# A change to a kernel

A Trainium2 kernel in raw Bass. Each change is traced through the code before it is run; then its result is given, and at the end why.

## The inputs

From the reference program:

~~~python
kernel_name = 'mk_xattn_ffn_d2_seqx_r4_a936d3'
~~~

The reference program's inputs, by name, type and shape:

~~~text
x: float32 [8, 256, 512]
ctx_2048: float32 [8, 256, 512]
mask_Bx1x2048_fk1: float32 [8, 1, 512]
mask_BxSx4224_bf0: bool [8, 256, 1056]
L0_xattn_Wq: float32 [256, 256]
L0_xattn_bq: float32 [256]
L0_xattn_Wk: float32 [256, 256]
L0_xattn_bk: float32 [256]
L0_xattn_Wv: float32 [256, 256]
L0_xattn_bv: float32 [256]
L0_ffn_weight1: bfloat16 [1408, 512]
L0_ffn_weight2: bfloat16 [1408, 512]
L0_ffn_weight3: bfloat16 [512, 1408]
L1_xattn_wq: float32 [512, 512]
L1_xattn_wk: float32 [512, 512]
L1_xattn_wv: float32 [512, 512]
L1_xattn_wo: float32 [512, 512]
L1_ffn_w1: float32 [1408, 512]
L1_ffn_w2: float32 [1408, 512]
L1_ffn_w3: float32 [512, 1408]
~~~

## The kernel

This version passes the check below. Parts that the changes do not touch are left out, as marked.

~~~python
from contextlib import ExitStack
import concourse.bass as bass
from concourse import mybir
F32 = mybir.dt.float32
BF16 = mybir.dt.bfloat16
FP16 = mybir.dt.float16
ALU = mybir.AluOpType
ACT = mybir.ActivationFunctionType
AX = mybir.AxisListType
P = 128
B = 8
S = 256
D = 512
F = 1408
DK = D // P
SK = S // P
FK = F // P
HEADS = 16
HD = S // HEADS
G = 4
NG = HEADS // G
LN_EPS = 1e-5
NEG = 1.0e6
Q_PART = [0, 0, 0, 1, 1, 2]
K_PART = [0, 1, 2, 0, 1, 0]
MASK_ROW = len(Q_PART) * HD
MASK_ROWS = 9
MAX_ROW = MASK_ROW + MASK_ROWS
STACK = MAX_ROW + 3
# ... lines 30 to 33 left out
QB = 64
# ... lines 35 to 38 left out
XS = 1024.0
HS = 64.0
def wait(eng, sem, value):
    if isinstance(value, int) and value <= 0:
        return
    eng.wait_ge(sem, value)
class Carrier:
    def __init__(self, engine, junk):
        self.engine, self.junk, self.n = engine, junk, 0
# ... lines 48 to 50 left out
class Chain:
    def __init__(self, eng, sem, base=0):
        self.eng, self.sem, self.base, self.n = eng, sem, base, 0
    def __call__(self, instruction):
        instruction.then_inc(self.sem, 1)
        self.n += 1
        self.eng.wait_ge(self.sem, self.base + self.n)
def make_tools(nc, ctx):
    def sb(name, shape, dt):
        return ctx.enter_context(nc.sbuf_tensor(name, shape, dt))
    def ps(name, shape, dt=F32):
        return ctx.enter_context(nc.psum_tensor(name, shape, dt))
    def sem(name):
        return ctx.enter_context(nc.semaphore(name))
    return sb, ps, sem
def weights_block(nc, keep, dram, A):
    early = ExitStack()
    sb, ps, sem = make_tools(nc, early)
    keep["early"] = early
# ... lines 70 to 75 stand in the diff
    sb, ps, sem = make_tools(nc, scope)
    WIDE = BPP * QB
    UNIT = WIDE // 4
    UB = BPP // 4
# ... lines 80 to 98 left out
    pt = pV[:].bitcast(BF16)
# ... lines 100 to 120 left out
    w_in = [sem(f"w_in{w}") for w in range(3)]
# ... lines 122 to 151 left out
        return max(n for n, part in enumerate(PEAKS) if part[0] <= w) + 1
# ... lines 153 to 179 left out
        flat = pt[:, 0:P * job[3]]
# ... lines 181 to 301 left out
        step = Chain(dve, chain)
# ... lines 303 to 403 left out
def head_attention_block(nc, keep, dram, A):
    W = keep["weights"]
    with ExitStack() as ctx:
        ctx.enter_context(W["scope"])
        sb, ps, sem = make_tools(nc, ctx)
# ... lines 409 to 420 left out
        cx = sb("cx", [P, SK, D], F32)
# ... lines 422 to 433 left out
        Qs = sb("Qs", [STACK, NG, G, D], BF16)
# ... lines 435 to 441 left out
        nrow = [sb(f"nrow{i}", [3 * G, D], BF16) for i in range(2)]
        U = W["U"]
        rs = sb("rs", [P, DK, G], F32)
# ... lines 445 to 451 stand in the diff
        rep_two = xin[0:1, 1, 2:4]
# ... lines 453 to 458 left out
        rowq = Qs[0:B].rearrange("p g h t -> p (g h) t")[:, 0:MASK_ROWS, :]
        rowk = Ks[0:B].rearrange("p g h t -> p (g h) t")[:, 0:MASK_ROWS + 3, :]
        names = ("w_in const_ln x_in  cx_in cx_read xr_in xr_read out_done out_store ln_stat ln_var ln_rstd ln_done "
# ... lines 462 to 468 stand in the diff
        filled = [sem(f"filled{i}") for i in range(NG)]
        maxrow = [sem(f"maxrow{i}") for i in range(NG)]
        x_t = A["x"].rearrange("b (k p) d -> b p k d", p=P)
# ... lines 472 to 519 left out
        def _(sp):
# ... lines 521 to 526 left out
            for t, src in ((wq, "a0wqt"), (wk, "a0wkt"), (wv, "a0wvt")):
                sp.dma_start(t[:], A[src].rearrange("(k p) o -> p k o", p=P)).then_inc(s["w_in"], 16)
            for t, src in ((bq, "a0bq"), (bk, "a0bk")):
                sp.dma_start(t[:], A[src].rearrange("(k p) -> p k", p=P),
                             allow_slow_non_contiguous=True).then_inc(s["w_in"], 16)
            sp.dma_start(bv[:], A["a0bv"].partition_broadcast(P)).then_inc(s["w_in"], 16)
            def load_x(b):
                wait(sp, s["ln_done"], 2 * b)
# ... lines 535 to 540 stand in the diff
                sp.dma_start(mrow[:], m_row[b, 0].partition_broadcast(P)).then_inc(s["mrow_in"], 16)
            def store_parts(b, ot):
                for n, to in enumerate((dram["q"], dram["k"])):
# ... lines 544 to 624 left out
                            x = nc.tensor.transpose(turned2[:, k // 2, c:c + P], xn2[:, t, P * k:P * (k + 1)], keep["identf"][:])
# ... lines 626 to 696 left out
            def values(b, g, c):
                pe.wait_ge(s["exp_done"], 64 * b + 16 * g + 4 * c + 4)
                if c == 0:
                    wait(pe, s["av_act"], 4 * b + g)
                    pe.wait_ge(s["vt_ready"], 4 * b + g + 1)
                for j in range(G):
                    x = nc.tensor.matmul(pV[32 * j:32 * (j + 1), :], vt[:, g % 2, c, j, :], prob[:, c, j, :],
                                         start=(c == 0), stop=(c == DK - 1))
                x.then_inc(s["av_pe"], 1)
# ... lines 706 to 745 left out
        def _(act):
            def q_evac(b, i, which=(0, 1)):
                for n in which:
# ... lines 749 to 751 left out
                    wait(act, s["q_pool"], 4 * b + 2 * i + n - 1)
                    nc.scalar.activation(qf[n][:], pM[:], ACT.Identity, bias=(bq4 if n == 0 else bk)[:, i:i + 1],
                                         scale=0.25 if n == 0 else 1.0).then_inc(s["q_act"], 1)
            def nm_evac(b, g):
                act.wait_ge(s["nm_pe"], 4 * b + g + 1)
                if g >= 2:
                    act.wait_ge(maxrow[g - 2], 16 * (b + 1))
# ... lines 759 to 766 stand in the diff
                    if j == 0:
                        wait(act, s["av_pe"], 16 * b + 4 * (g - 1) + c + 1)
                    nc.scalar.activation(prob[:, c, j, :], pB[(64 * b + 16 * g + 4 * c + j) % 3], ACT.Exp).then_inc(s["exp_done"], 1)
            def av_evac(b, g):
                act.wait_ge(s["av_pe"], 16 * b + 4 * g + 4)
                wait(act, s["t_pe"], 4 * b + g)
# ... lines 773 to 806 left out
        def _(pool):
# ... lines 808 to 840 left out
            def value_group(b, g):
# ... lines 842 to 847 left out
                wait(pool, s["av_pe"], 16 * b + 4 * (g - 1))
                carry()
                for c in range(DK):
                    x = nc.gpsimd.tensor_scalar(vt[:, g % 2, c, :, 0:HD],
# ... lines 852 to 857 stand in the diff
            def mask_parts(src, a, b, c):
                mask_step(copy(a, src))
                mask_step(nc.gpsimd.tensor_tensor(mr, src, a, ALU.subtract))
# ... lines 861 to 875 left out
            split(0, 0)
# ... lines 877 to 886 stand in the diff
                        value_group(b + 1, 0)
# ... lines 888 to 895 left out
        def _(dve):
# ... lines 897 to 953 left out
            def ln_apply(b):
                dve.wait_ge(s["ln_rstd"], b + 1)
                wait(dve, s["q_pe"], 4 * b - 1)
# ... lines 957 to 962 stand in the diff
                    if u == 0:
                        wait(dve, s["nmp_done"], 4 * b + g - 1)
                    nc.vector.tensor_reduce(nmx[:, g % 2, u // 4, u % 4:u % 4 + 1], pA[(64 * b + 16 * g + u) % 3], AX.X, ALU.max,
                                            negate=True).then_inc(s["max_done"], 1)
            def max_parts(b, g):
                e = 4 * b + g
                src = nmx[:, g % 2, :, :]
# ... lines 970 to 1010 left out
            for u in W["vector"](dve):
                if u == 3:
                    ln_stats(0)
                if u == 4:
                    ln_apply(0)
                    dve.wait_ge(s["w_in"], 96)
                    nc.vector.tensor_scalar(bq4[:], bq[:], 0.25, None, ALU.mult).then_inc(s["bias"], 1)
# ... lines 1018 to 1020 left out
                    ln_stats(1)
# ... lines 1022 to 1027 stand in the diff
            maxima(0, 1, 0, 12)
            def body(b, first, last, ending):
                for g in range(NG):
                    for c in range(DK):
                        nb, ng, u0, next_one = row_units(b, g, c)
                        for half in range(2):
# ... lines 1034 to 1044 left out
                            if last and half:
# ... lines 1046 to 1055 left out
                                elif (g, c) == (3, 2):
                                    dense_norm(1)
                            if g == 2 and c == 3 and not last:
# ... lines 1059 to 1064 stand in the diff
            normalise(B - 1, NG - 1)
            residual(B - 1)
def dense_block(nc, keep, dram, A, out):
    with ExitStack() as ctx:
# ... lines 1069 to 1075 stand in the diff
        st = sb("stats", [P, SK, 6], F32)
# ... lines 1077 to 1083 stand in the diff
        hid0 = sb("hid0", [P, 2, FK, S], FP16)
        hid_scale = keep["hid_scale"]
# ... lines 1086 to 1089 left out
        thr = sb("threshold", [P, 3], F32)
# ... lines 1091 to 1113 stand in the diff
        dve_did = sem("dve_did")
# ... lines 1115 to 1117 left out
        chain = sem("dve_chain")
# ... lines 1119 to 1122 left out
        tern = sem("tern")
# ... lines 1124 to 1131 left out
        JOBS = (ups(0, 0) + [("turn", 0, 1, 0), ("down", 0, 0, 0)] + ups(0, 1)
                + [("turn", 1, 0, 0), ("down", 0, 1, 0), ("k", 1, 0, 0), ("q", 1, 0, 0), ("v", 1, 0, 0), ("turn", 1, 1, 0),
                   ("s", 1, 0, 0), ("k", 1, 1, 0), ("q", 1, 1, 0), ("pt", 1, 0, 0), ("v", 1, 1, 0), ("s", 1, 1, 0),
                   ("av", 1, 0, 0), ("pt", 1, 1, 0), ("wo", 1, 0, 0), ("av", 1, 1, 0),
                   ("turn", 2, 0, 0), ("wo", 1, 1, 0)]
                + ups(2, 0) + [("turn", 2, 1, 0), ("down", 2, 0, 0)] + ups(2, 1)
                + [("turn", 0, 0, 0), ("down", 2, 1, 0)])
# ... lines 1139 to 1149 stand in the diff
            return N + n if n < 0 else n
        def made_at(it, n):
            return N * it + n + 1
        def act_at(it, n):
            return A_PER * it + sum(acts(j) for j in JOBS[:n + 1])
        def dve_at(it, n):
            return D_PER * it + sum(dves(j) for j in JOBS[:n + 1])
        def find(kind, l, h, i=0):
            return JOBS.index((kind, l, h, i))
        def turn_count(fn, it, l, h):
            n = find("turn", l, h)
            if (l, h) == (0, 0):
                return {"made": N * (it - 1) + n + 1 if not isinstance(it, int) or it else 0,
                        "act": A_PER * (it - 1) + sum(acts(j) for j in JOBS[:n + 1]) if not isinstance(it, int) or it else 0,
                        "dve": D_PER * (it - 1) + sum(dves(j) for j in JOBS[:n + 1]) if not isinstance(it, int) or it else 0}[fn]
            return {"made": made_at, "act": act_at, "dve": dve_at}[fn](it, n)
        def ln_index(it, l, h):
            return 6 * it + 2 * l + h - 2
        flt = [A["f1w1t"].rearrange("(k p) f -> p k f", p=P), A["f1w2t"].rearrange("(k p) f -> p k f", p=P),
               A["f1w3t"].rearrange("(k p) f -> p k f", p=P)]
# ... lines 1170 to 1176 stand in the diff
                return [(0, UNIT, flt[t][:, c, :])]
            lo, hi = UNIT * c, UNIT * (c + 1)
            a, z = -(-lo // D), hi // D
            parts = [(a * D - lo, z * D - lo, flt[t][:, a:z, :])]
            if lo < a * D:
                parts.append((0, a * D - lo, flt[t][:, a - 1, lo - (a - 1) * D:D]))
            if z * D < hi:
                parts.append((z * D - lo, UNIT, flt[t][:, z, 0:hi - z * D]))
            return parts
# ... lines 1186 to 1191 stand in the diff
        ct_src = A["ctxt"].rearrange("b (k p) t -> b p k t", p=P)
        block = ctx.enter_context(nc.Block())
# ... lines 1194 to 1201 stand in the diff
                elif again:
# ... lines 1203 to 1205 left out
                for lo, hi, src in runs(n):
                    dst = wf[n % 2][:, lo:hi]
                    if len(src.shape) == 3:
                        dst = dst.rearrange("p (k d) -> p k d", d=D)
                    sp.dma_start(dst, src).then_inc(wf_in[n % 2], 16)
# ... lines 1211 to 1216 stand in the diff
                sp.wait_ge(sum_out, 16)
# ... lines 1218 to 1232 stand in the diff
                    sp.wait_ge(x_out[h], 16 * (it + 1))
# ... lines 1234 to 1237 left out
                body(it)
# ... lines 1239 to 1256 stand in the diff
            def turn(it, l, h, ps_, ln_no):
# ... lines 1258 to 1261 left out
                        y = nc.tensor.transpose(ps_[:, k // 2, c:c + P], xn[:, t, P * k:P * (k + 1)], keep["identf"][:])
                return y
            def product(it, job, ps_):
# ... lines 1265 to 1280 left out
                if kind == "down":
# ... lines 1282 to 1285 left out
                    for f in range(FK):
                        if f % 2 == 0:
                            pe.wait_ge(dve_did, dve_at(it, find("up", l, h, f // 2)))
                        for r in range(parts):
                            for t in range(SK):
# ... lines 1291 to 1321 stand in the diff
                    for k in range(DK):
                        for t in range(SK):
                            c = (k % 2) * S + t * P
                            y = nc.tensor.transpose(ps_[:, k // 2, c:c + P], pr[h][:, t, P * k:P * (k + 1)],
# ... lines 1326 to 1356 stand in the diff
            body(B // 2 - 1, True)
        @block.scalar
        def _(act):
            def part(it, n, job, count):
                kind, l, h, i = job
                src = bank[n % 4]
# ... lines 1363 to 1388 stand in the diff
                nc.scalar.activation(f1[t][:, UNIT * c:UNIT * (c + 1)], wf[n % 2], ACT.Abs,
                                     accum_out=asum[:, t, c:c + 1]).then_inc(wf_summed[n % 2], 1)
            act.wait_ge(stored, 16 * B + 16)
            def body(it, last=False):
                for n, job in enumerate(JOBS):
                    if acts(job) and not (last and job == ("turn", 0, 0, 0)):
# ... lines 1395 to 1400 stand in the diff
            body(B // 2 - 1, True)
# ... lines 1402 to 1414 left out
        def _(dve):
# ... lines 1416 to 1437 left out
            def part(it, n, job, count, acount, step):
# ... lines 1439 to 1466 left out
                elif kind == "down":
                    dve.wait_ge(made, count)
                    s_ = hid_scale[:, 1:2] if l == 0 else 1.0 / HS
                    nc.vector.scalar_tensor_tensor(x[:, h].rearrange("p a b -> p (a b)"), flat, s_,
                                                   x[:, h].rearrange("p a b -> p (a b)"), ALU.mult,
                                                   ALU.add).then_inc(dve_did, 1)
# ... lines 1473 to 1487 stand in the diff
                nc.vector.tensor_reduce(tsum[:], asum[:], AX.X, ALU.add).then_inc(rows_summed, 1)
# ... lines 1489 to 1492 left out
            def ternary(n, step):
# ... lines 1494 to 1497 left out
                nc.vector.scalar_tensor_tensor(out, wf[n % 2], thr[:, t:t + 1], out, ALU.is_gt,
                                               ALU.subtract).then_inc(tern, 1)
            dve.wait_ge(stored, 16 * B + 16)
# ... lines 1501 to 1512 stand in the diff
                        if lo == 0:
# ... lines 1514 to 1519 left out
                    if kind in ("down", "wo") and l < 2:
                        dve.wait_ge(dve_did, dve_at(it, n))
# ... lines 1522 to 1527 stand in the diff
                body(it, base=lead + per * it)
            body(B // 2 - 1, True, base=lead + per * (B // 2 - 1))
def build(nc, A, out, stop_after=3):
    dram = {
        "peak": nc.dram_tensor("scr_peak", (3, BLOCKS), F32, kind="Internal").ap(),
        "rep": nc.dram_tensor("scr_rep", (3, BLOCKS), BF16, kind="Internal").ap(),
        "rowq": nc.dram_tensor("scr_rowq", (B, MASK_ROWS, D), BF16, kind="Internal").ap(),
        "rowk": nc.dram_tensor("scr_rowk", (B, MASK_ROWS + 3, D), BF16, kind="Internal").ap(),
        "q": nc.dram_tensor("scr_q", (B, 3, S, D), BF16, kind="Internal").ap(),
        "k": nc.dram_tensor("scr_k", (B, 3, S, D), BF16, kind="Internal").ap(),
        "x1": nc.dram_tensor("scr_x1", (B, S, D), F32, kind="Internal").ap(),
    }
    with ExitStack() as ctx:
        sb, ps, sem = make_tools(nc, ctx)
        keep = {
            "identf": sb("identf", [P, P], F32),
            "identb": sb("identb", [P, P], BF16),
            "f0": [sb("f0w1", [P, DK, F], BF16), sb("f0w2", [P, DK, F], BF16), sb("f0w3", [P, FK, D], BF16)],
            "f1": [sb("f1w1", [P, DK, F], BF16), sb("f1w2", [P, DK, F], BF16), sb("f1w3", [P, FK, D], BF16)],
        }
# ... lines 1548 to 1574 left out
    arrays, A = {}, {}
    for name, of in list(_INS.items()) + list(_TURNED.items()):
        a = laid_out(name, np.asarray(inputs[of]))
        arrays[f"in_{name}"] = a
        A[name] = nc.dram_tensor(f"in_{name}", a.shape, mybir.dt.from_np(a.dtype), kind="ExternalInput").ap()
# ... lines 1580 to 1583 left out
~~~

## The check

Each version is built for the chip and then run in the instruction-level simulator with its race detector on. The run must end, and the outputs must be finite and agree with the reference within bounds. A version can fail by a data race, a semaphore race, a deadlock, NaN or inf, wrong values, a read of memory that it has not written, or a refusal by the build. The simulator fills memory that was never written with NaN and refuses most reads of bytes that still belong to an earlier tile.

## Change 1, to the kernel above

~~~diff
--- before.py
+++ after.py
@@ -70,6 +70,7 @@
     keep["x_early"] = sb("x_early", [P, 3 * SK * D], F32)
     keep["x_parts"] = sb("x_parts", [P, 2, DK, S], FP16)
     keep["hid_scale"] = sb("hid_scale", [P, 2], F32)
+    keep["ctx_top"] = sb("ctx_top", [P, B], F32)
     keep["x_in"] = [sem(f"x_in2_{h}") for h in range(2)]
     keep["out_store"] = sem("out_store")
     scope = ExitStack()
@@ -445,7 +446,7 @@
         O = W["O"]
         x2, xn2 = early_tiles(keep)
         xh, xl = keep["x_parts"][:, 0], keep["x_parts"][:, 1]
-        hid_scale = keep["hid_scale"]
+        hid_scale, ctx_top = keep["hid_scale"], keep["ctx_top"]
         rep_rows = xin[0:SP_P, 0, 0:P].bitcast(BF16).rearrange("p (w j) -> p w j", w=2)
         one_row = xin[0:1, 0, P:2 * P]
         rep_top = xin[0:SP_P, 1, 0:2]
@@ -462,7 +463,7 @@
                  "mrow_in mrow_read mall_in mcol_pe mcol_set msrc_set q_pe q_act q_mul q_pool q_store v_pe v_dve vt_ready a_pe max_done "
                  "nm_a nmp_done nm_pe nm_act b_pe exp_done av_pe av_act t_pe t_a t_done o_pe bias dch plch vt_zero vcopy "
                  "mask_in mask_chain mask_done mask_out rep_in rep_peaked rep_turned rep_read rep_peaked_one scale_chain scale_one scale_all scale_done "
-                 "x_turned x_high x_low")
+                 "x_turned x_high x_low cx_topped")
         s = {n: sem(n) for n in names.split() if n != "out_store"}
         s["out_store"] = keep["out_store"]
         q_out = [sem(f"q_out{i}") for i in range(2)]
@@ -535,6 +536,7 @@
                 sp.dma_start(xin[:], x_t[b]).then_inc(s["x_in"], 16)
             def load_ctx(b):
                 wait(sp, s["v_pe"], 2 * b)
+                wait(sp, s["cx_topped"], b)
                 sp.dma_start(cx[:], c_t[b]).then_inc(s["cx_in"], 16)
             def load_mrow(b):
                 wait(sp, s["mrow_read"], 4 * b)
@@ -759,8 +761,6 @@
                 else:
                     wait(act, maxrow[g + 2], 16 * b)
                 nc.scalar.activation(nrow[g % 2][:], pM[0:3 * G, :], ACT.Copy).then_inc(s["nm_act"], 1)
-                act.wait_ge(s["nm_act"], 4 * b + g + 1)
-                act.dma_start(Qs[MAX_ROW:MAX_ROW + 3, g, :, :], nrow[g % 2][:]).then_inc(maxrow[g], 16)
             def exps(b, g, c, half):
                 for j in (2 * half, 2 * half + 1):
                     act.wait_ge(s["b_pe"], 64 * b + 16 * g + 4 * c + j + 1)
@@ -852,6 +852,10 @@
                                                 vst[:, c, 4 * HD * g:4 * HD * (g + 1)].rearrange("p (j d) -> p j d", d=HD),
                                                 msrc[:, c:c + 1], 1.0, ALU.mult, ALU.mult)
                     x.then_inc(s["vt_ready"] if c == DK - 1 else s["vcopy"], 1)
+            def max_rows(b, g):
+                pool.wait_ge(s["nm_act"], 4 * b + g + 1)
+                wait(pool, s["b_pe"], 64 * b + 16 * g - 48)
+                pool.dma_start(Qs[MAX_ROW:MAX_ROW + 3, g, :, :], nrow[g % 2][:]).then_inc(maxrow[g], 16)
             mask_step = Chain(pool, s["mask_chain"])
             def copy(a, src):
                 return nc.gpsimd.tensor_scalar(a, src, 1.0, 0.0, ALU.mult, ALU.add)
@@ -877,10 +881,15 @@
             split(0, 1)
             ln_pow(1)
             value_group(0, 0)
+            max_rows(0, 0)
             def body(b, first, last, ending):
                 for g in range(NG):
                     if not last and g < 2:
                         split(b + 1, g, (0,))
+                    if g < NG - 1:
+                        max_rows(b, g + 1)
+                    elif not last:
+                        max_rows(b + 1, 0)
                     if g < NG - 1:
                         value_group(b, g + 1)
                     elif not last:
@@ -957,6 +966,10 @@
                 for k in range(SK):
                     nc.vector.tensor_scalar(tgt[:, k, :], xin[:, k, :], mv[:, k, 0:1], rstd[:, k:k + 1],
                                             ALU.subtract, ALU.mult).then_inc(s["ln_done"], 1)
+            def context_peak(b):
+                dve.wait_ge(s["cx_in"], 16 * (b + 1))
+                nc.vector.tensor_reduce(ctx_top[:, b:b + 1], cx[:].rearrange("p k d -> p (k d)"), AX.X, ALU.max,
+                                        apply_absolute_value=True).then_inc(s["cx_topped"], 1)
             def maxima(b, g, u0, n):
                 for u in range(u0, u0 + n):
                     dve.wait_ge(s["a_pe"], 64 * b + 16 * g + u + 1)
@@ -1022,6 +1035,7 @@
                 if u == 10:
                     v_evac(0, 0)
             v_evac(0, 1)
+            context_peak(0)
             maxima(0, 0, 0, 16)
             max_parts(0, 0)
             ln_apply(1)
@@ -1059,6 +1073,8 @@
                                 v_evac(b + 1, half)
                         if g == 1 and c == 3 and not ending:
                             ln_stats(b + 2)
+                        if g == 2 and c == 1 and not last:
+                            context_peak(b + 1)
                         if g == 3 and c == 2 and not ending:
                             ln_apply(b + 2)
             over_sequences(body)
@@ -1069,7 +1085,7 @@
         ctx.enter_context(keep["early"])
         sb, ps, sem = make_tools(nc, ctx)
         UNIT = FK * D // 4
-        wat = {n: sb("w1" + n, [P, DK, D], F32) for n in ("q", "k", "v", "o")}
+        wat = {n: sb("w1" + n, [P, 2, DK, D], FP16) for n in ("q", "k", "v", "o")}
         halfpow = sb("halfpow2", [P, 2], F32)
         vjunk = sb("vjunk2", [P, 64], F32)
         x, xn = early_tiles(keep)
@@ -1077,7 +1093,6 @@
         mv = sb("meanvar", [P, SK, 2], F32)
         rstd = sb("rstd2", [P, SK], F32)
         xh, xl = keep["x_parts"][:, 0], keep["x_parts"][:, 1]
-        xt = sb("xt", [P, DK, S], F32)
         th = sb("th", [P, 2, S], F32)
         ga = sb("gate", [P, 2, S], F32)
         hv = sb("hv", [P, 2, S], F32)
@@ -1091,23 +1106,47 @@
         nthr = sb("neg_threshold", [P, 3], F32)
         hid1 = sb("hid1", [P, 2, FK, S], FP16)
         wf = [hid1[:, i].rearrange("p f t -> p (f t)").bitcast(F32) for i in range(2)]
-        qt = sb("qt", [P, DK, S], F32)
-        kt = sb("kt", [P, DK, S], F32)
-        v = [sb(f"v{h}", [P, SK, D], F32) for h in range(2)]
-        cn = [sb(f"cn{h}", [P, SK, D], F32) for h in range(2)]
-        ct = [sb(f"ct{h}", [P, DK, S], F32) for h in range(2)]
-        pr = [sb(f"pr{h}", [P, SK, D], F32) for h in range(2)]
-        pT = sb("pT", [P, DK, S], F32)
-        oT = sb("oT", [P, DK, S], F32)
+        att = sb("att", [P, 8, DK * S], F32)
+        parts = [att[:, i].bitcast(FP16).rearrange("p (r k n) -> p r k n", r=2, n=S) for i in range(4)]
+        qt, kt, pT, oT = parts
+        v = [att[:, 4 + h].bitcast(FP16).rearrange("p (r k d) -> p r k d", r=2, d=D) for h in range(2)]
+        pr = [att[:, 6 + h].rearrange("p (k d) -> p k d", d=D) for h in range(2)]
+        cn = [sb(f"cn{h}", [P, 2, SK, D], FP16) for h in range(2)]
+        ct = [sb(f"ct{h}", [P, 2, DK, S], FP16) for h in range(2)]
+        WAT = ("k", "v", "q", "o")
+        raw = {n: att[:, 2 * i:2 * i + 2].rearrange("p a n -> p (a n)") for i, n in enumerate(WAT)}
+        stage = [sb(f"context{i}", [P, DK * S], F32) for i in range(2)]
+        tops = sb("tops", [P, 5], F32)
+        top5 = sb("top5", [5, 1], F32)
+        diag5 = sb("diag5", [5, 5], F32)
+        ones5 = sb("ones5", [5, P], F32)
+        bound = sb("bound", [P, 5], F32)
+        inv = sb("bound_inv", [P, 6], F32)
+        scale = sb("att_scale", [P, 6], F32)
+        unscale = sb("att_unscale", [P, 6], F32)
+        kv_scale = sb("kv_scale", [P, 2], F32)
+        s_scale = sb("s_scale", [P, 1], F32)
+        o_scale = sb("o_scale", [P, 1], F32)
         mx = sb("mx", [P, SK], F32)
         bias = sb("bias", [P, SK], F32)
         rsum = [sb(f"rsum{h}", [P, SK], F32) for h in range(2)]
         rinv = sb("rinv", [P, SK], F32)
         bank = [ps(f"double{i}", [P, 2, D]) for i in range(4)]
-        w_in = sem("w_in2")
         const = sem("const2")
         x_in, stored = keep["x_in"], keep["out_store"]
-        c_in = [sem(f"c_in{h}") for h in range(2)]
+        raw_in = {n: sem(f"raw_{n}_in") for n in WAT}
+        stage_in = [sem(f"context{i}_in") for i in range(2)]
+        ctx_high = sem("ctx_high")
+        ctx_low = sem("ctx_low")
+        topped = sem("topped")
+        top_turned = sem("top_turned")
+        top_diag = sem("top_diag")
+        top_spread = sem("top_spread")
+        top_read = sem("top_read")
+        att_chain = sem("att_chain")
+        att_set = sem("att_set")
+        w_high = sem("w_high")
+        w_low = sem("w_low")
         x_out = [sem(f"x_out{h}") for h in range(2)]
         made = sem("made")
         act_did = sem("act_did")
@@ -1139,11 +1178,11 @@
         N = len(JOBS)
         assert N % 4 == 0
         ACTS = {"up", "q", "k", "v", "s", "pt", "av", "turn"}
-        DVES = {"up", "s", "down", "wo"}
+        DVES = ACTS | {"down", "wo"}
         def acts(job):
             return job[0] in ACTS
         def dves(job):
-            return job[0] in DVES or (job[0] == "turn" and job[1] != 1)
+            return job[0] in DVES
         A_PER = sum(acts(j) for j in JOBS)
         D_PER = sum(dves(j) for j in JOBS)
         def at(n):
@@ -1170,7 +1209,14 @@
         f1 = [keep["f1"][t][:].rearrange("p k f -> p (k f)") for t in range(3)]
         CHUNKS = 12
         SUM_AFTER = [3, 4, 5, 6, 8, 9, 10, 11, 12, 13, 14, 16]
-        MAKE_BEFORE = {("s", 1, 0, 0): (0, 2), ("s", 1, 1, 0): (2, 10), ("wo", 1, 0, 0): (10, 12)}
+        MAKE_BEFORE = {("s", 1, 0, 0): (0, 2), ("k", 1, 1, 0): (2, 3), ("q", 1, 1, 0): (3, 4), ("pt", 1, 0, 0): (4, 5),
+                       ("v", 1, 1, 0): (5, 6), ("s", 1, 1, 0): (6, 7), ("av", 1, 0, 0): (7, 9), ("av", 1, 1, 0): (9, 11),
+                       ("turn", 2, 0, 0): (11, 12)}
+        TOP_AFTER = {0: "k", 1: "v", 2: "q", 3: "o"}
+        SPLIT_AFTER = {9: "k", 10: "q", 11: "v", 12: "o"}
+        CONTEXT_AFTER = [14, 15, 18, 20]
+        def context(i):
+            return (ct, cn)[i // 2][i % 2], 4 + i // 2
         def runs(n):
             t, c = n // 4, n % 4
             if t < 2:
@@ -1186,6 +1232,12 @@
         def chunk_loads(n, again):
             upto = sum(len(runs(m)) for m in range(n % 2, n + 1, 2))
             return 16 * (upto + again * sum(len(runs(m)) for m in range(n % 2, CHUNKS, 2)))
+        def halves(kind, h, r):
+            return {"q": qt, "k": kt, "v": v[h], "pt": pT, "av": oT}[kind][:, r].rearrange("p a b -> p (a b)")
+        def by(kind):
+            if kind in "kv":
+                return kv_scale[:, "kv".index(kind):"kv".index(kind) + 1]
+            return {"q": 1.0 / (XS * D), "pt": 2.0 ** 15, "av": 1.0 / (2.0 ** 15 * D)}[kind]
         x_src = dram["x1"].rearrange("b (k p) d -> b p k d", p=P)
         o_dst = out.rearrange("b (k p) d -> b p k d", p=P)
         c_src = A["ctx"].rearrange("b (k p) d -> b p k d", p=P)
@@ -1194,8 +1246,9 @@
         @block.sync
         def _(sp):
             sp.wait_ge(stored, 16 * B + 16)
-            for n in ("q", "k", "v", "o"):
-                sp.dma_start(wat[n][:], A[f"a1w{n}t"].rearrange("(k p) e -> p k e", p=P)).then_inc(w_in, 16)
+            for n in WAT:
+                sp.dma_start(raw[n].rearrange("p (k e) -> p k e", e=D),
+                             A[f"a1w{n}t"].rearrange("(k p) e -> p k e", p=P)).then_inc(raw_in[n], 16)
             def load_chunk(n, again):
                 if again and n < 2:
                     sp.wait_ge(wf_summed[n], CHUNKS // 2)
@@ -1211,6 +1264,8 @@
             def ternary_chunks():
                 for n in range(CHUNKS):
                     load_chunk(n, False)
+                load_context(0, 2)
+                load_context(0, 3)
                 sp.wait_ge(rows_summed, 1)
                 row = dram["peak"][0, 0:3 * P]
                 sp.dma_start(row.rearrange("(p w) -> p w", w=3), tsum[:]).then_inc(sum_out, 16)
@@ -1218,15 +1273,18 @@
                 sp.dma_start(gsum[:], row.partition_broadcast(P)).then_inc(sum_in, 16)
                 for n in range(CHUNKS):
                     load_chunk(n, True)
-            def contexts(it, h):
-                sp.dma_start(cn[h][:], c_src[2 * it + h]).then_inc(c_in[h], 16)
-                sp.dma_start(ct[h][:], ct_src[2 * it + h]).then_inc(c_in[h], 16)
+            def load_context(it, i):
+                wait(sp, ctx_low, 4 * it + i - 1)
+                src = (ct_src, c_src)[i // 2][2 * it + i % 2]
+                sp.dma_start(stage[i % 2][:].rearrange("p (k n) -> p k n", n=src.shape[-1]), src).then_inc(stage_in[i % 2], 16)
             def body(it, last=False):
-                for h in range(2):
-                    wait(sp, made, made_at(it, find("av", 1, h)) - N)
-                    contexts(it, h)
+                load_context(it, 0)
+                load_context(it, 1)
                 if isinstance(it, int) and it == 0:
                     ternary_chunks()
+                else:
+                    load_context(it, 2)
+                    load_context(it, 3)
                 for h in range(2):
                     sp.wait_ge(dve_did, dve_at(it, find("down", 2, h)) - (last and h == 1))
                     sp.dma_start(o_dst[2 * it + h], x[:, h]).then_inc(x_out[h], 16)
@@ -1239,18 +1297,12 @@
             body(B // 2 - 1, True)
         @block.tensor
         def _(pe):
-            def turned_by(n):
-                job = JOBS[n]
-                if job[0] in ("up", "down", "wo") or (job[0] == "turn" and job[1] != 1):
-                    return "dve"
-                return "act"
             def free(it, n):
                 m = n - 4
                 if m >= 0:
-                    sem_, val = (dve_did, dve_at(it, m)) if turned_by(m) == "dve" else (act_did, act_at(it, m))
+                    sem_, val = dve_did, dve_at(it, m)
                 else:
-                    m += N
-                    sem_, val = (dve_did, dve_at(it, m) - D_PER) if turned_by(m) == "dve" else (act_did, act_at(it, m) - A_PER)
+                    sem_, val = dve_did, dve_at(it, m + N) - D_PER
                 if isinstance(val, int) and val <= 0:
                     return
                 pe.wait_ge(sem_, val)
@@ -1291,31 +1343,38 @@
                                 y = nc.tensor.matmul(ps_[:, t, :], hid[:, r, f, P * t:P * (t + 1)], w[:, f, :],
                                                      start=(f == 0 and r == 0), stop=(f == FK - 1 and r == parts - 1))
                     return y
+                first = isinstance(it, int) and it == 0 and h == 0
                 if kind in "qk":
                     if kind == "k":
-                        pe.wait_ge(act_did, turn_count("act", it, 1, h))
-                        if isinstance(it, int) and it == 0 and h == 0:
-                            pe.wait_ge(w_in, 64)
+                        wait(pe, dve_did, turn_count("dve", it, 1, h))
+                    if first:
+                        pe.wait_ge(w_low, {"k": 1, "q": 2}[kind])
                     for e in range(DK):
                         for k in range(DK):
-                            y = nc.tensor.matmul(ps_[:, e // 2, (e % 2) * S:(e % 2 + 1) * S],
-                                                 wat[kind][:, k, P * e:P * (e + 1)], xt[:, k, :],
-                                                 start=(k == 0), stop=(k == DK - 1))
+                            for r, part in ((0, xh), (0, xl), (1, xh)):
+                                y = nc.tensor.matmul(ps_[:, e // 2, (e % 2) * S:(e % 2 + 1) * S],
+                                                     wat[kind][:, r, k, P * e:P * (e + 1)], part[:, k, :],
+                                                     start=(k == 0 and r == 0 and part is xh), stop=(k == DK - 1 and r == 1))
                     return y
                 if kind == "v":
+                    if first:
+                        pe.wait_ge(w_low, 3)
                     for t in range(SK):
                         for k in range(DK):
-                            y = nc.tensor.matmul(ps_[:, t, :], xt[:, k, P * t:P * (t + 1)], wat["v"][:, k, :],
-                                                 start=(k == 0), stop=(k == DK - 1))
+                            for r, part in ((0, xh), (1, xh), (0, xl)):
+                                y = nc.tensor.matmul(ps_[:, t, :], part[:, k, P * t:P * (t + 1)], wat["v"][:, r, k, :],
+                                                     start=(k == 0 and r == 0 and part is xh), stop=(k == DK - 1 and part is xl))
                     return y
                 if kind == "s":
-                    pe.wait_ge(act_did, act_at(it, find("q", 1, h)))
-                    pe.wait_ge(c_in[h], 32 * (it + 1))
+                    pe.wait_ge(dve_did, dve_at(it, find("k", 1, h)))
+                    pe.wait_ge(ctx_low, 4 * it + h + 1)
+                    pe.wait_ge(dve_did, dve_at(it, find("q", 1, h)))
                     for t in range(SK):
                         for n, keys in enumerate((ct[h], kt)):
                             for k in range(DK):
-                                y = nc.tensor.matmul(ps_[:, t, S * n:S * (n + 1)], qt[:, k, P * t:P * (t + 1)], keys[:, k, :],
-                                                     start=(k == 0), stop=(k == DK - 1))
+                                for q, r in ((0, 0), (0, 1), (1, 0)):
+                                    y = nc.tensor.matmul(ps_[:, t, S * n:S * (n + 1)], qt[:, q, k, P * t:P * (t + 1)],
+                                                         keys[:, r, k, :], start=(k == 0 and q == r), stop=(k == DK - 1 and q == 1))
                     return y
                 if kind == "pt":
                     pe.wait_ge(act_did, act_at(it, find("s", 1, h)))
@@ -1326,31 +1385,50 @@
                                                     keep["identf"][:])
                     return y
                 if kind == "av":
-                    pe.wait_ge(act_did, act_at(it, find("pt", 1, h)))
+                    pe.wait_ge(dve_did, dve_at(it, find("v", 1, h)))
+                    pe.wait_ge(ctx_low, 4 * it + 2 + h + 1)
+                    pe.wait_ge(dve_did, dve_at(it, find("pt", 1, h)))
                     for e in range(DK):
                         for k in range(DK):
                             val = cn[h] if k < SK else v[h]
-                            y = nc.tensor.matmul(ps_[:, e // 2, (e % 2) * S:(e % 2 + 1) * S],
-                                                 val[:, k % SK, P * e:P * (e + 1)], pT[:, k, :],
-                                                 start=(k == 0), stop=(k == DK - 1))
+                            for q, r in ((0, 0), (1, 0), (0, 1)):
+                                y = nc.tensor.matmul(ps_[:, e // 2, (e % 2) * S:(e % 2 + 1) * S],
+                                                     val[:, r, k % SK, P * e:P * (e + 1)], pT[:, q, k, :],
+                                                     start=(k == 0 and q == r), stop=(k == DK - 1 and r == 1))
                     return y
+                if first:
+                    pe.wait_ge(w_low, 4)
                 pe.wait_ge(act_did, act_at(it, find("av", 1, h)))
-                for t in range(SK):
-                    for k in range(DK):
-                        y = nc.tensor.matmul(ps_[:, t, :], oT[:, k, P * t:P * (t + 1)], wat["o"][:, k, :],
-                                             start=(k == 0), stop=(k == DK - 1))
+                for q, keep_ in ((0, (0, 1)), (1, (0,))):
+                    if q:
+                        pe.wait_ge(dve_did, dve_at(it, find("av", 1, h)))
+                    for t in range(SK):
+                        for k in range(DK):
+                            for r in keep_:
+                                y = nc.tensor.matmul(ps_[:, t, :], oT[:, q, k, P * t:P * (t + 1)], wat["o"][:, r, k, :],
+                                                     start=(q == 0 and k == 0 and r == 0), stop=(q == 1 and k == DK - 1))
                 return y
+            spare = bank[5 % 4][:, 1, :]
             def body(it, last=False):
                 for n, job in enumerate(JOBS):
                     if last and job == ("turn", 0, 0, 0):
                         continue
                     free(it, n)
+                    if isinstance(it, int) and it == 0 and n == 9:
+                        pe.wait_ge(top_read, 1)
                     if job[0] == "turn":
                         idx = ln_index(it, job[1], job[2]) + (6 if job[1:3] == (0, 0) else 0)
                         y = turn(it, job[1], job[2], bank[n % 4], 2 * idx + 2)
                     else:
                         y = product(it, job, bank[n % 4])
                     y.then_inc(made, 1)
+                    if isinstance(it, int) and it == 0 and n == 6:
+                        pe.wait_ge(topped, 5)
+                        nc.tensor.matmul(spare[0:5, 0:P], tops[:], keep["identf"][:], start=True,
+                                         stop=True).then_inc(top_turned, 1)
+                    if isinstance(it, int) and it == 0 and n == 7:
+                        pe.wait_ge(top_diag, 1)
+                        nc.tensor.matmul(spare[:, P:P + 5], ones5[:], diag5[:], start=True, stop=True).then_inc(top_spread, 1)
             body(0)
             with pe.Fori(1, B // 2 - 1) as it:
                 body(it)
@@ -1363,26 +1441,32 @@
                 act.wait_ge(made, count)
                 flat = src[:].rearrange("p a b -> p (a b)")
                 if kind == "turn":
-                    if l == 1:
-                        wait(act, made, made_at(it, find("v", 1, 1)) - N if h == 0 else made_at(it, find("v", 1, 0)))
-                        y = nc.scalar.activation(xt[:].rearrange("p k t -> p (k t)"), flat, ACT.Copy)
-                    else:
-                        y = nc.scalar.activation(xh[:].rearrange("p k t -> p (k t)"), flat, ACT.Copy, scale=XS)
+                    y = nc.scalar.activation(xh.rearrange("p k t -> p (k t)"), flat, ACT.Copy, scale=XS)
                 elif kind == "up":
                     m = UPS[i][1]
                     wait(act, dve_did, dve_at(it, n) - 1)
                     y = nc.scalar.activation(th[:, 0:m, :], src[:, 0:m, 0:S], ACT.Tanh, scale=0.5 / XS)
                 elif kind in ("q", "k", "v", "pt", "av"):
-                    dst = {"q": qt, "k": kt, "v": v[h], "pt": pT, "av": oT}[kind]
-                    y = nc.scalar.activation(dst[:].rearrange("p a b -> p (a b)"), flat, ACT.Copy)
+                    y = nc.scalar.activation(halves(kind, h, 0), flat, ACT.Copy, scale=by(kind))
                 else:
                     act.wait_ge(dve_did, dve_at(it, n))
                     for t in range(SK):
                         y = nc.scalar.activation(pr[h][:, t, :], src[:, t, :], ACT.Exp, bias=bias[:, t:t + 1],
-                                                 scale=float(D) ** -0.5, accum_out=rsum[h][:, t:t + 1])
+                                                 scale=s_scale[:], accum_out=rsum[h][:, t:t + 1])
                         if t < SK - 1:
                             y.then_inc(chain_a, 1)
                 y.then_inc(act_did, 1)
+            def weight_high(n):
+                act.wait_ge(raw_in[n], 16)
+                act.wait_ge(att_set, 1)
+                i = WAT.index(n)
+                nc.scalar.activation(wat[n][:, 0].rearrange("p k e -> p (k e)"), raw[n], ACT.Copy,
+                                     scale=scale[:, i:i + 1]).then_inc(w_high, 1)
+            def context_high(it, i):
+                dst, c = context(i)
+                act.wait_ge(stage_in[i % 2], 16 * (2 * it + i // 2 + 1))
+                nc.scalar.activation(dst[:, 0].rearrange("p a b -> p (a b)"), stage[i % 2][:], ACT.Copy,
+                                     scale=scale[:, c:c + 1]).then_inc(ctx_high, 1)
             def magnitudes(n):
                 t, c = n // 4, n % 4
                 act.wait_ge(wf_in[n % 2], chunk_loads(n, 0))
@@ -1395,6 +1479,12 @@
                         part(it, n, job, made_at(it, n))
                     if isinstance(it, int) and it == 0 and n in SUM_AFTER:
                         magnitudes(SUM_AFTER.index(n))
+                    if isinstance(it, int) and it == 0 and n in SPLIT_AFTER:
+                        weight_high(SPLIT_AFTER[n])
+                    if isinstance(it, int) and it == 0 and n == 15:
+                        act.wait_ge(w_low, 4)
+                    if n in CONTEXT_AFTER:
+                        context_high(it, CONTEXT_AFTER.index(n))
             body(0)
             with act.Fori(1, B // 2 - 1) as it:
                 body(it)
@@ -1473,15 +1563,60 @@
                 elif kind == "s":
                     dve.wait_ge(made, count)
                     step(nc.vector.tensor_reduce(mx[:], src[:], AX.X, ALU.max, negate=True))
-                    nc.vector.tensor_scalar(bias[:], mx[:], float(D) ** -0.5, None, ALU.mult).then_inc(dve_did, 1)
+                    nc.vector.tensor_scalar(bias[:], mx[:], s_scale[:], None, ALU.mult).then_inc(dve_did, 1)
+                elif kind in ("q", "k", "v", "pt", "av"):
+                    dve.wait_ge(act_did, acount)
+                    nc.vector.scalar_tensor_tensor(halves(kind, h, 1), flat, by(kind), halves(kind, h, 0), ALU.mult,
+                                                   ALU.subtract).then_inc(dve_did, 1)
                 else:
                     dve.wait_ge(made, count)
                     step(nc.vector.reciprocal(rinv[:], rsum[h][:]))
+                    step(nc.vector.tensor_scalar(rinv[:], rinv[:], o_scale[:], None, ALU.mult))
                     for t in range(SK):
                         y = nc.vector.scalar_tensor_tensor(x[:, h, t, :], src[:, t, :], rinv[:, t:t + 1], x[:, h, t, :],
                                                            ALU.mult, ALU.add)
                     y.then_inc(dve_did, 1)
                     dve.wait_ge(dve_did, dve_at(it, n))
+            def weight_top(n):
+                dve.wait_ge(raw_in[n], 16)
+                i = WAT.index(n)
+                nc.vector.tensor_reduce(tops[:, i:i + 1], raw[n], AX.X, ALU.max, apply_absolute_value=True).then_inc(topped, 1)
+            def context_top():
+                nc.vector.tensor_reduce(tops[:, 4:5], keep["ctx_top"][:], AX.X, ALU.max).then_inc(topped, 1)
+            def top_of_all(step):
+                dve.wait_ge(top_turned, 1)
+                step(nc.vector.tensor_reduce(top5[:], bank[5 % 4][0:5, 1, 0:P], AX.X, ALU.max))
+                nc.vector.tensor_scalar(diag5[:], keep["identf"][0:5, 0:5], top5[:], None, ALU.mult).then_inc(top_diag, 1)
+            def attention_scales(step):
+                dve.wait_ge(top_spread, 1)
+                nc.vector.tensor_scalar(bound[:], bank[5 % 4][:, 1, P:P + 5], 1.0e-15, None, ALU.max).then_inc(top_read, 1)
+                dve.wait_ge(top_read, 1)
+                step(nc.vector.reciprocal(inv[:, 0:4], bound[:, 0:4]))
+                step(nc.vector.scalar_tensor_tensor(inv[:, 4:6], bound[:, 0:2], float(D),
+                                                    bound[:, 4:5].broadcast_to([P, 2]), ALU.mult, ALU.max))
+                step(nc.vector.reciprocal(inv[:, 4:6], inv[:, 4:6]))
+                bits = inv[:].bitcast(mybir.dt.int32)
+                step(nc.vector.tensor_scalar(bits, bits, 0x7F800000, None, ALU.bitwise_and))
+                step(nc.vector.tensor_scalar(scale[:], inv[:], 2.0 ** 15, None, ALU.mult))
+                step(nc.vector.reciprocal(unscale[:], scale[:]))
+                step(nc.vector.scalar_tensor_tensor(kv_scale[:], scale[:, 4:6], 1.0 / XS, unscale[:, 0:2], ALU.mult, ALU.mult))
+                step(nc.vector.scalar_tensor_tensor(s_scale[:], unscale[:, 2:3], float(D) ** 0.5, unscale[:, 4:5],
+                                                    ALU.mult, ALU.mult))
+                nc.vector.scalar_tensor_tensor(o_scale[:], unscale[:, 5:6], float(D), unscale[:, 3:4],
+                                               ALU.mult, ALU.mult).then_inc(att_set, 1)
+                dve.wait_ge(att_set, 1)
+            def weight_low(n):
+                i = WAT.index(n)
+                dve.wait_ge(w_high, list(SPLIT_AFTER.values()).index(n) + 1)
+                nc.vector.scalar_tensor_tensor(wat[n][:, 1].rearrange("p k e -> p (k e)"), raw[n], scale[:, i:i + 1],
+                                               wat[n][:, 0].rearrange("p k e -> p (k e)"), ALU.mult,
+                                               ALU.subtract).then_inc(w_low, 1)
+            def context_low(it, i):
+                dst, c = context(i)
+                dve.wait_ge(ctx_high, 4 * it + i + 1)
+                nc.vector.scalar_tensor_tensor(dst[:, 1].rearrange("p a b -> p (a b)"), stage[i % 2][:], scale[:, c:c + 1],
+                                               dst[:, 0].rearrange("p a b -> p (a b)"), ALU.mult,
+                                               ALU.subtract).then_inc(ctx_low, 1)
             def thresholds(step):
                 for i in range(2):
                     dve.wait_ge(wf_summed[i], CHUNKS // 2)
@@ -1501,12 +1636,14 @@
             carry = Carrier(nc.vector, vjunk)
             start = Chain(dve, chain)
             start(nc.vector.memset(vjunk[:], 0.0))
+            start(nc.vector.memset(ones5[:], 1.0))
             lead = start.n
             def body(it, last=False, base=None):
                 step = Chain(dve, chain, base)
                 tstep = Chain(dve, chain_t)
+                astep = Chain(dve, att_chain)
                 for n, job in enumerate(JOBS):
-                    if not dves(job) or (last and job == ("turn", 0, 0, 0)):
+                    if last and job == ("turn", 0, 0, 0):
                         continue
                     if isinstance(it, int) and it == 0 and job in MAKE_BEFORE:
                         lo, hi = MAKE_BEFORE[job]
@@ -1522,6 +1659,19 @@
                         norm(it, l + 1, h, step)
                     elif kind == "down" and not last:
                         norm(it + 1, 0, h, step)
+                    if isinstance(it, int) and it == 0:
+                        if n in TOP_AFTER:
+                            weight_top(TOP_AFTER[n])
+                        if n == 3:
+                            context_top()
+                        if n == 6:
+                            top_of_all(astep)
+                        if n == 7:
+                            attention_scales(astep)
+                        if n in SPLIT_AFTER:
+                            weight_low(SPLIT_AFTER[n])
+                    if n in CONTEXT_AFTER:
+                        context_low(it, CONTEXT_AFTER.index(n))
                 return step.n
             per = body(0, base=lead)
             with dve.Fori(1, B // 2 - 1) as it:
~~~

### Trace

1. The hunks in the diff's order.
- Early tiles: `ctx_top` [P, 8] F32 joins `keep`.
- Head names: new semaphore `cx_topped`. `load_ctx` gains a wait on it.
- ACT `nm_evac` loses its wait and DMA. Pool gains `max_rows`, which writes `Qs[MAX_ROW:MAX_ROW + 3, g]` from `nrow`.
- DVE gains `context_peak`, at the start and at (g, c) = (2, 1).
- Dense tiles: `wat`, `cn`, `ct` become FP16 halves. `att` holds q, k, pT, oT, v, pr and, earlier, the raw weights. `stage` and small scale tiles are new.
- `DVES` covers all kinds. `MAKE_BEFORE` is spread out, with new schedules for tops, splits and contexts.
- SP: raw loads and `load_context`. PE: `free` uses only `dve_did`; three-term products; two small matmuls in `spare`.
- ACT and DVE: halves, weight splits, context splits and scales.

2. Is the moved DMA still ordered? Pool waits `nm_act >= 4b+g+1`, so `nrow` is written. It waits `b_pe >= 64b+16g-48`, which is 64(b-1)+16g+16: every score unit of (b-1, g) has read the old rows. For b=0 the value is at most 0 and there is no older reader. Reuse of `nrow` stays under ACT's waits on `maxrow[g-2]` and `maxrow[g+2]`, still raised by 16 per DMA. The data edges hold.

3. Can Pool block a cycle? In body (b, g), `max_rows(b, g+1)` waits for maxima of g+1, formed while group g runs. Group g's values need `vt_ready` 4b+g+1, issued by the previous trip. `q_evac` needs the split two items back: those for b+1 are issued at g=0 and 1, before `max_rows(b+1, 0)` at g=3. The middle of the Pool body is left out; no printed edge closes a cycle.

4. `context_peak(b+1)` at (2, 1) waits `cx_in >= 16(b+2)`. `load_ctx(b+1)` needs `cx_topped >= b+1`, given by the peak of b one body earlier, and `v_pe` 2(b+1), whose evacuations stand at (2, 3) of the earlier body. The last body skips it, so columns 0 and 1..7 are all written. At the start, `load_ctx(1)` waits for the peak after `v_evac(0, 1)`; SP's startup order is left out. The column index in the loop is a Python int, as Bass slices allow.

5. Space in the dense block. The removed buffers hold 52 KiB and the new ones 32+16+8 = 56 KiB; `wat` stays 32768 B. In bytes: identities 768, feed-forward weights 67584, early 16392, `ctx_top` 32, `wat` 32768, th/ga/hv 6144, hid0 and hid1 22528, att 32768, cn/ct 16384, stage 8192: 203560. Small visible tiles, `ones5` (512), `vjunk2` (256) and the scales add roughly 1.2 KB. Against about 212992 B, some 8 KB remain for the four unseen lines; the visible `gsum` load of 3P floats takes 1536. Room is likely.

6. Job numbers, with 11 f-tiles in six `up` jobs: 0-5, turn 6, down 7, ups 8-13, turn 14, down 15, k 16, q 17, v 18, turn 19, s 20, k 21, q 22, pt 23, v 24, s 25, av 26, pt 27, wo 28, av 29, turn 30, wo 31, ups 32-37, turn 38, down 39, ups 40-45, turn 46, down 47. N=48.

7. `free` now waits on DVE alone; for `s`, ACT's Exp reads the bank after `dve_did`. Job 24 reuses the bank of job 20: is the Exp done? PE runs job 23 first, and `pe.wait_ge(act_did, act_at(it, find("s", 1, h)))` covers it. Job 29 reuses that of 25, and job 27 waits likewise. The other shared kinds have DVE wait `acount` before their read.

8. Scratch matmuls: `spare` is bank 1's second half. Job 5 has one f-tile there and uses only half 0; job 1 was freed before job 5. PE at 6 waits `topped` 5, supplied by DVE jobs 0-3. The transposed tops go to DVE at 6, `top_diag` goes to PE at 7, `top_spread` to DVE at 7. PE job 9, which overwrites the bank, waits `top_read`. Each half slice is a 2 KiB bank, so job 5's readers touch another bank.

9. Raw weights alias: k in att 0-1, v 2-3, q 4-5, o 6-7. First overwrite is kt by ACT at 16. ACT at 15 runs `act.wait_ge(w_low, 4)`, and DVE raises the fourth at 12 after its last raw read. The split order k, q, v, o matches PE's 1, 2, 3 and 4. ACT at 9 needs `att_set`, given at DVE 7. No cycle.

10. Contexts: index n = 4it+i needs `ctx_low >= n-1`, the use two earlier. At it=0 SP loads 0 and 1, then chunks, then contexts 2 and 3 after `ctx_low` 1 and 2 (DVE 14 and 15). Thresholds stand before job 20; their sums end at ACT 16, so SP is past both loads. ACT 18 waits `stage_in[0]` 32, which is met. `ct[0]` is rewritten at ACT 14 after `made` 15 of that trip, so the previous trip's s 20 has finished. The ternary ranges cover 0..11, ending at 30, before hid1 is rewritten at 32.

11. `xh` is shared now. Turn 14 follows ups 13, turn 19 follows v 18, turn 30 follows v 24; ACT's `made` wait covers these readers in PE order. DVE's turn branch is left out; it served l=0 and 2 already.

12. Accumulation flags: in `s` the start is (0,0) at k=0 and the stop (1,0) at k=3; in `av` the stop falls on r=1; in `v` on `xl`. In `wo` the two t groups stay open together, but in separate banks, each started once. Clearing bits in a bank touches only finished groups.

13. Scales: weights reach at most 2^15; q is divided by XS·D and stays at or below 2^15; k and v are bounded by D·max weight, joined with the context maximum. `s_scale` = unscale_q·D·unscale_4·D^-0.5, hence D^0.5. The sum of 512 exponentials is bounded by D, so oT is safe, and `o_scale` undoes scale 5, D and scale o. The integer AND is a raw-bit operation; the Trainium skill's page on DVE scalar operands says immediates there are raw patterns.

14. Counters: `ones5` makes lead 2, and each body's base uses it. The extra `wo` step falls in every trip. `astep` is used only at it=0. In the last trip only job 46 is missing, and SP subtracts one for h=1. DVE's dependent small operations go through `step` or an explicit wait.

15. No fault follows from the printed lines. The riskiest new access is ACT's write of kt over raw k, closed by `act.wait_ge(w_low, 4)`. What remains open is unseen startup order on SP and Pool, where a deadlock could hide. The forecast is a pass.

Verdict before the run: it passes the check (chance of passing: 75 in 100).

### Result

The version passed the check. It also gave the right result on a Trainium2 chip.

## Why change 1 passed

A near version failed with a data race:

~~~text
RaceCondition: Single-core race (core 0)
WRITE(hid1) without proper synchronization with prior op WRITE(hid1) that updates wf_in0 to 224, but this WRITE only waited on wf_in0 >= 208. The prior op is SDMA packets on HWDGE queue of SP (qSPDynamicHW) engines 0,1,2,3,4,5,6,7,8,9,10,11,12,13,14,15 (#391 on engine 0).
Prior Instruction I-9857 :  SP DMACopy wait:S[tern]>=7 out=[dt.float32@hid1_set:[[2816, 128], [512, 2], [1, 512]]] in=[dt.float32@in_f1w3t_set:[[512, 128], [65536, 2], [1, 512]]] queue=qSPDynamicHW mode=Copy oob_is_err=True cce_op=AluOpType.bypass single_packet=False ant_dge_precooked=True  update:S[wf_in0]+=16
[cut]
~~~

From that version to this one:

~~~diff
--- before.py
+++ after.py
@@ -1210,8 +1210,7 @@
         CHUNKS = 12
         SUM_AFTER = [3, 4, 5, 6, 8, 9, 10, 11, 12, 13, 14, 16]
-        MAKE_BEFORE = {("s", 1, 0, 0): (0, 1), ("k", 1, 1, 0): (1, 2), ("q", 1, 1, 0): (2, 3), ("v", 1, 1, 0): (3, 4),
-                       ("s", 1, 1, 0): (4, 5), ("av", 1, 0, 0): (5, 6), ("av", 1, 1, 0): (6, 7), ("turn", 2, 0, 0): (7, 8),
-                       ("up", 2, 0, 1): (8, 9), ("up", 2, 0, 2): (9, 10), ("up", 2, 0, 3): (10, 11),
-                       ("up", 2, 0, 4): (11, 12)}
+        MAKE_BEFORE = {("s", 1, 0, 0): (0, 2), ("k", 1, 1, 0): (2, 3), ("q", 1, 1, 0): (3, 4), ("pt", 1, 0, 0): (4, 5),
+                       ("v", 1, 1, 0): (5, 6), ("s", 1, 1, 0): (6, 7), ("av", 1, 0, 0): (7, 9), ("av", 1, 1, 0): (9, 11),
+                       ("turn", 2, 0, 0): (11, 12)}
         TOP_AFTER = {0: "k", 1: "v", 2: "q", 3: "o"}
         SPLIT_AFTER = {9: "k", 10: "q", 11: "v", 12: "o"}
~~~

The easiest break is `hid1`: `wf` is a bitcast view of it, so the third layer's weight chunks are streamed through the bytes that the `up` jobs of l=2 later fill. `MAKE_BEFORE` keeps this right: all 12 ternary chunks are consumed by `("turn", 2, 0, 0): (11, 12)`, job 30, and the first l=2 `up` is job 32. Every load has then been waited for and read before `hid1` is rewritten.

The near version's list ended only at `("up", 2, 0, 4): (11, 12)`, with chunk 7 made at `("turn", 2, 0, 0)`. `chunk_loads` for the even chunks gives 144 after the first pass and 208 for chunk 6 again; the first of chunk 8's two runs then raises the count to 224, and `chunk_loads` for chunk 8 is 240. The message has that same pair: a DMA gated by `tern>=7`, reading `f1w3t` as 2 by 512, raises `wf_in0` to 224, and a later write waited only for 208. The writer's instruction is cut; it is likely the l=2 `up` at job 32. Which hid buffer l=2 writes, and the wait inside `ternary`, stand on left-out lines.

The rule comes from the message: a write must have proper synchronization with the earlier DMA write to the same bytes, here by a wait for its semaphore value. The DMA skill page agrees that only the full increment means the data has landed. The older `MAKE_BEFORE` also finished early, at `("wo", 1, 0, 0): (10, 12)`.

The trace in hindsight. Step 10 decided it: "The ternary ranges cover 0..11, ending at 30, before hid1 is rewritten at 32" is exactly the edge that the near version lacks. Recounted and sound: job numbers with N=48, the 203560 B sum, 64b+16g-48, lead 2 and the `stage_in` value 32. Step 15 named another access, ACT's write of kt over raw k, as the riskiest; its line `act.wait_ge(w_low, 4)` does close that one. Steps 3, 4 and 15 left startup order and the middle of the Pool body open, and steps 5, 7 and 11 leaned on unprinted allocations or branches; the passing run shows no deadlock, refusal or race there.

To carry over. When a change reschedules the consumption of chunks streamed through a buffer that aliases a later tile, check that the last chunk's load is waited for and read before the first job that writes the tile, counting the DMA semaphore per run.
